# A change to a kernel

A Trainium2 kernel in Tile for eight cores. Each change is traced through the code before it is run; then its result is given, and at the end why.

## The inputs

From the reference program:

~~~python
kernel_name = 'mk_adj_resnorm_d2_adj_r2_957858'
~~~

The reference program's inputs, by name, type and shape, before any split over the cores:

~~~text
x: bfloat16 [16, 512, 512]
adj: bfloat16 [16, 512, 512]
L0_gnn_router_w: bfloat16 [512, 4]
L0_gnn_router_b: bfloat16 [4]
L0_gnn_expert_w: bfloat16 [4, 512, 512]
L0_gnn_bn_gamma: bfloat16 [4, 512]
L0_gnn_bn_beta: bfloat16 [4, 512]
L1_gnn_Wq: bfloat16 [512, 512]
L1_gnn_Wk: bfloat16 [512, 512]
L1_gnn_Wv: bfloat16 [512, 512]
L1_gnn_Wo: bfloat16 [512, 512]
~~~

## The kernel

This version passes the check below. Parts that the changes do not touch are left out, as marked.

~~~python
import contextlib
from collections import deque
import numpy as np
import concourse.bass as bass
from concourse import mybir
from concourse.kernels.custom_comms.operand import get_peer_info
from concourse.libnrt import ArmIdentity
F32 = mybir.dt.float32
BF16 = mybir.dt.bfloat16
I32 = mybir.dt.int32
AF = mybir.ActivationFunctionType
ALU = mybir.AluOpType
AX = mybir.AxisListType
PE = mybir.EngineType.PE
POOL = mybir.EngineType.Pool
ACT = mybir.EngineType.Activation
DVE = mybir.EngineType.DVE
SP = mybir.EngineType.SP
NB = 2
N = 512
D = 512
T = 4
NE = 4
NH = 16
HD = 32
BN_EPS = 1e-5
LN_EPS = 1e-5
LMID = 20.0
LDEV = 60.0
NG = 2 * T + 2
ADJ2 = 225.0
GROUPS = [list(range(8))]
def input_shard_spec():
    return {
        "x": (("core_a", "core_b", "hbm"), None, None),
        "adj": (("core_a", "core_b", "hbm"), None, None),
    }
def kernel(tc, ins, outs):
    nc = tc.nc
    x, adj, out = ins["x"], ins["adj"], outs[0]
    pid = nc.sync.partition_id()
    ident_np = np.eye(128, dtype=np.float32)
    sel_np = np.zeros((128, 16), np.float32)
# ... lines 44 to 46 left out
    sel_np[8:16, 9] = 1.0
    sel_np[:, 10:14] = np.arange(4)[None, :]
    ident_d = nc.inline_tensor(ident_np, "ident_f32")
    sel_d = nc.inline_tensor(sel_np, "sel_f32")
    pa_of = {}
    for k in range(128):
        a = ArmIdentity(k, n=128)
        pa_of[a.logical] = a.pa
    with contextlib.ExitStack() as st:
        cp = st.enter_context(tc.sbuf_pool(name="const", bufs=1))
        wp = st.enter_context(tc.sbuf_pool(name="work", bufs=1))
        pp = st.enter_context(tc.sbuf_pool(name="probs", bufs=2))
        sp = st.enter_context(tc.sbuf_pool(name="small", bufs=2))
        ps = st.enter_context(tc.psum_pool(name="ps", bufs=5))
        po = st.enter_context(tc.psum_pool(name="po", bufs=2))
        pf = st.enter_context(tc.psum_pool(name="pf", bufs=1))
        def bank(dt=F32):
            return ps.tile([128, 512 if dt == F32 else 1024], dt, name="s", tag="s")
        def olbank(dt=F32):
            return po.tile([128, 512 if dt == F32 else 1024], dt, name="ol", tag="ol")
        def fbank():
            return pf.tile([128, 512], F32, name="f", tag="f")
# ... lines 69 to 72 left out
        xn = [wp.tile([128, T, D], BF16, name=f"xn{b}", tag=f"A{b}") for b in range(NB)]
        an = [wp.tile([128, T, N], BF16, name=f"an{b}", tag=f"B{b}") for b in range(NB)]
        identf = cp.tile([128, 128], F32, name="identf")
        self32 = cp.tile([128, 16], F32, name="self32")
        rwb = cp.tile([128, T, NE], BF16, name="rwb")
        rbb = cp.tile([128, NE], BF16, name="rbb")
        gb = cp.tile([32, 128], BF16, name="gb")
        wraw = {}
        def load_w(w):
            wraw[w] = wp.tile([128, T, D], BF16, name=f"raw{w}", tag=f"R{w}")
            nc.sync.dma_start(out=wraw[w][:], in_=ins[f"L1_gnn_{w}"][:, :].rearrange("(t p) h -> p t h", p=128))
# ... lines 84 to 100 left out
        warm = cp.tile([128, 512], BF16, name="warm")
        nc.vector.memset(warm[:], 0.0)
        def warm_pe(n, mk=fbank):
            w = mk()
            for _ in range(n):
                nc.tensor.matmul(w[:], lhsT=warm[:, 0:128], rhs=warm[:], start=True, stop=True)
        warm_pe(6)
        ones_f = cp.tile([128, 128], F32, name="ones_f")
        nc.vector.memset(ones_f[:], 1.0)
        ones32 = cp.tile([128, 32], BF16, name="ones32")
        nc.vector.memset(ones32[:], 1.0)
        inv_d = cp.tile([128, 1], BF16, name="inv_d")
        nc.vector.memset(inv_d[:], 1.0 / D)
        eps = cp.tile([128, 1], F32, name="eps")
        nc.vector.memset(eps[:], LN_EPS)
        identb = cp.tile([128, 128], BF16, name="identb")
        nc.vector.tensor_copy(identb[:], identf[:])
        rwf = cp.tile([128, T, NE], F32, name="rwf")
        nc.vector.tensor_copy(rwf[:], rwb[:])
        def rsqrt_ln(dst, src):
            nc.scalar.activation(dst, src, AF.Ln, bias=eps[:])
        def rsqrt_exp(dst):
            nc.scalar.activation(dst, dst, AF.Exp, scale=-0.5)
        def rsqrt_eps(dst, src):
            rsqrt_ln(dst, src)
            rsqrt_exp(dst)
        xT = [wp.tile([128, T, N], BF16, name=f"xT{b}", tag=f"X{b}") for b in range(NB)]
        aT = [wp.tile([128, T, N], BF16, name=f"aT{b}", tag=f"D{b}") for b in range(NB)]
        eT = [wp.tile([128, T, N], BF16, name=f"eT{b}") for b in range(NB)]
        oT = [wp.tile([128, T, N], BF16, name=f"oT{b}", tag=f"Z{b}") for b in range(NB)]
        tT = [wp.tile([128, T, N], BF16, name=f"tT{b}", tag=f"F{b}") for b in range(NB)]
        wsel = [wp.tile([128, T, D], BF16, name=f"wsel{b}", tag=f"C{b}") for b in range(NB)]
        ST = cp.tile([128, NB, T, 2], F32, name="ST")
        xs = cp.tile([128, NB, T], F32, name="xs")
        sc = cp.tile([1, NB, NE], F32, name="sc")
        oh1 = cp.tile([1, NB, NE], F32, name="oh1")
        oh = cp.tile([128, NB, NE], F32, name="oh")
        idx = cp.tile([1, NB], I32, name="idx")
        iota = self32[:, 10:14]
        def transpose4(src, outs_, t_outer):
            order = [(t, h) for t in range(T) for h in range(T)] if t_outer else [(t, h) for h in range(T) for t in range(T)]
            for t, h in order:
                nc.tensor.transpose(
                    outs_[h][:, t * 128 : (t + 1) * 128], src[:, t, h * 128 : (h + 1) * 128], identb[:]
                )
        def x_transpose(b):
            tps = [bank(BF16), olbank(BF16), olbank(BF16), bank(BF16)]
            transpose4(xn[b], tps, False)
            for h in range(T):
                nc.scalar.activation(xT[b][:, h, :], tps[h][:, 0:512], AF.Copy, accum_out=xs[:, b, h : h + 1])
        def adj_transpose(b):
            tps = [bank(BF16), olbank(BF16), bank(BF16), olbank(BF16)]
            transpose4(an[b], tps, b == 0)
            for m in range(T):
                if m % 2 and b == 0:
                    nc.scalar.activation(aT[b][:, m, :], tps[m][:, 0:512], AF.Copy)
                else:
                    nc.vector.tensor_copy(aT[b][:, m, :], tps[m][:, 0:512])
        def route(b):
# ... lines 160 to 167 left out
            mx = sp.tile([1, 1], F32, name="mx")
            nc.vector.tensor_reduce(mx[:], sc[:, b, :], axis=AX.X, op=ALU.max)
            pen = sp.tile([1, NE], F32, name="pen")
            nc.vector.tensor_scalar(pen[:], sc[:, b, :], mx[:], 4.0, op0=ALU.is_lt, op1=ALU.mult)
            nc.vector.tensor_tensor(pen[:], pen[:], iota[0:1, :], op=ALU.add)
            mi = sp.tile([1, 1], F32, name="mi")
# ... lines 174 to 181 left out
            )
        def agg(b, hs=range(T), extra_dve=None):
            for h in hs:
                tps = bank()
                for m in range(T):
                    nc.tensor.matmul(
                        tps[:], lhsT=xn[b][:, m, h * 128 : (h + 1) * 128], rhs=aT[b][:, m, :],
                        start=m == 0, stop=m == T - 1,
                    )
                nc.vector.tensor_copy(tT[b][:, h, :], tps[:])
                if extra_dve:
                    extra_dve(h)
        def expert(b, extra_act=None, extra_dve=None):
            for k in range(T):
# ... lines 196 to 201 left out
                bs = sp.tile([128, 6], F32, name="bs")
# ... lines 203 to 209 left out
        rsw = {w: cp.tile([128, T], F32, name=f"rs{w}") for w in ("Wq", "Wk", "Wv")}
        def row_mean(w, t):
            junk = sp.tile([128, D], BF16, name="junk")
            nc.scalar.activation(junk[:], wraw[w][:, t, :], AF.Copy, scale=1.0 / D, accum_out=rsw[w][:, t : t + 1])
        def center(w, t):
            nc.vector.tensor_scalar(wraw[w][:, t, :], wraw[w][:, t, :], rsw[w][:, t : t + 1], None, op0=ALU.subtract)
        goodp = cp.tile([128, NG], F32, name="goodp")
        lacc = cp.tile([128, 256], F32, name="lacc")
        nc.gpsimd.memset(lacc[:], 0.0)
        aq = [wp.tile([128, 7, 1, N], BF16, name=f"aq{b}", tag=f"G{3 + b}") for b in range(NB)]
        def adj_square(b):
            for m in range(T):
                nc.gpsimd.tensor_tensor(aq[b][:, m, 0, :], aT[b][:, m, :], aT[b][:, m, :], op=ALU.mult)
        def adj_guard():
            f = fbank()
            for b in range(NB):
                for m in range(T):
                    for t in range(T):
                        nc.tensor.matmul(
                            f[:, b * T + t : b * T + t + 1], lhsT=aq[b][:, m, 0, t * 128 : (t + 1) * 128],
                            rhs=ones32[:, 0:1], start=b == 0 and m == 0 and t == 0,
                            stop=b == NB - 1 and m == T - 1 and t == T - 1,
                        )
            arow = cp.tile([128, 2 * T], F32, name="arow")
            nc.vector.tensor_copy(arow[:], f[:, 0 : 2 * T])
            nc.vector.tensor_scalar(goodp[:, 0 : 2 * T], arow[:], ADJ2, None, op0=ALU.is_le)
            nc.vector.scalar_tensor_tensor(
                goodp[:, 0 : 2 * T], arow[:], 0.0, goodp[:, 0 : 2 * T], op0=ALU.is_gt, op1=ALU.mult
            )
        def exp_adj(b):
            for h in range(2):
                nc.scalar.activation(eT[b][:, 2 * h : 2 * h + 2], aT[b][:, 2 * h : 2 * h + 2], AF.Exp, scale=2.0)
# ... lines 242 to 260 left out
        def gsel_compute():
# ... lines 262 to 264 left out
            for b in range(NB):
                gtmp = sp.tile([128, 2, T, NE], F32, name="gtmp")
# ... lines 267 to 273 left out
        gbT = cp.tile([128, 2, NE, T], F32, name="gbT")
        gsel = cp.tile([128, 2, NB, T], F32, name="gsel")
# ... lines 276 to 280 left out
        ohs = cp.tile([16, NE], F32, name="ohs")
        nc.vector.tensor_scalar(ohs[:], oh[0:16, 0, :], self32[0:16, 8:9], None, op0=ALU.mult)
        nc.vector.scalar_tensor_tensor(ohs[:], oh[0:16, 1, :], self32[0:16, 9:10], ohs[:], op0=ALU.mult, op1=ALU.add)
        oha = cp.tile([128, NE], F32, name="oha")
        with tc.collective(replica_groups=GROUPS, shared_outs=[oha[:]], sems=1) as cc:
            (recv,) = cc.sems
            inc = cc.remote_dma_broadcast_einops(oha[:], ohs[:], remote_sem=recv, repeat="R p f -> S (R p) f")
            cc.wait_inc(recv, inc, acquire=[oha[:]])
        expert(0, extra_act=lambda k: row_mean("Wv", k), extra_dve=lambda k: center("Wk", k))
        expert(1, extra_dve=lambda k: k < 1 and center("Wv", k))
        wT = {w: wp.tile([128, T, D], BF16, name=f"wT{w}") for w in ("Wq", "Wk", "Wv", "Wo")}
        def transpose_w(w, act=(1, 3), tiles=range(T)):
            for h in tiles:
                tp = bank(BF16)
                for t in range(T):
                    nc.tensor.transpose(tp[:, t * 128 : (t + 1) * 128], wraw[w][:, t, h * 128 : (h + 1) * 128], identb[:])
                if h in act:
                    nc.scalar.activation(wT[w][:, h, :], tp[:, 0:512], AF.Copy)
                else:
                    nc.vector.tensor_copy(wT[w][:, h, :], tp[:, 0:512])
        transpose_w("Wo", act=range(T))
        sq = cp.tile([128, NB, T], F32, name="sq")
# ... lines 303 to 306 left out
        stm = cp.tile([16, 128], F32, name="stm")
        nc.vector.tensor_copy(stm[:], sps[0:16, 0:128])
        sta = cp.tile([128, 128], F32, name="sta")
        with tc.collective(replica_groups=GROUPS, shared_outs=[sta[:]], sems=1) as cc:
            (recv,) = cc.sems
            inc = cc.remote_dma_broadcast_einops(sta[:], stm[:], remote_sem=recv, repeat="R p f -> S (R p) f")
            cc.wait_inc(recv, inc, acquire=[sta[:]])
        match = cp.tile([128, NB], F32, name="match")
        mtmp = cp.tile([128, NB, NE], F32, name="mtmp")
# ... lines 316 to 320 left out
        cps = olbank()
        nc.tensor.matmul(cps[:, 0:NB], lhsT=ones_f[:], rhs=match[:], start=True, stop=True)
        for t in range(1, T):
            center("Wv", t)
        transpose_w("Wk")
        cnt = cp.tile([128, NB], F32, name="cnt")
        rcnt = cp.tile([128, NB], F32, name="rcnt")
        nc.vector.tensor_scalar(cnt[:], cps[:, 0:NB], 0.125, 1.0 / N, op0=ALU.mult, op1=ALU.max)
        nc.vector.reciprocal(rcnt[:], cnt[:])
        nc.vector.tensor_tensor(match[:], match[:], rcnt[:], op=ALU.mult)
        selm = cp.tile([128, NB, 8], F32, name="selm")
# ... lines 332 to 336 left out
        transpose_w("Wv")
        pst = olbank()
        nc.tensor.matmul(pst[:, 0:16], lhsT=sta[:], rhs=selm[:].rearrange("p b c -> p (b c)"), start=True, stop=True)
        mv = pst[:, 0:16].rearrange("p (b t s) -> p b t s", b=NB, s=2)
        m2 = cp.tile([128, NB, T], F32, name="m2")
        mean = cp.tile([128, NB, T], F32, name="mean")
        nc.vector.tensor_copy(mean[:], mv[:, :, :, 0])
        nc.vector.tensor_tensor(m2[:], mv[:, :, :, 0], mean[:], op=ALU.mult)
        nc.vector.tensor_tensor(m2[:], mv[:, :, :, 1], m2[:], op=ALU.subtract)
        av = cp.tile([128, NB, T], F32, name="av")
        bv = cp.tile([128, NB, T], F32, name="bv")
        rsqrt_eps(av[:], m2[:])
        nc.vector.tensor_tensor(av[:], av[:], gsel[:, 0], op=ALU.mult)
        nc.vector.tensor_tensor(bv[:], mean[:], av[:], op=ALU.mult)
        nc.vector.tensor_tensor(bv[:], gsel[:, 1], bv[:], op=ALU.subtract)
        adj_guard()
        warm_pe(8, bank)
        chunks = [(0, 0, 2), (0, 2, 2), (1, 0, 2), (1, 2, 1), (1, 3, 1)]
        G = []
        ob = [wp.tile([128, T, D], BF16, name=f"ob{b}", tag=["RWv", "RWo"][b]) for b in range(NB)]
        oTn = [wp.tile([128, T, N], BF16, name=f"oTn{b}", tag=["RWq", "RWk"][b]) for b in range(NB)]
        zT = [wp.tile([128, T, N], BF16, name=f"zT{b}", tag=f"F{b}") for b in range(NB)]
        zs = [wp.tile([128, T, N], BF16, name=f"zs{b}", tag=f"C{b}") for b in range(NB)]
        qT = [wp.tile([128, T, N], BF16, name=f"qT{b}", tag=f"A{b}") for b in range(NB)]
        kT = [wp.tile([128, T, N], BF16, name=f"kT{b}", tag=f"B{b}") for b in range(NB)]
        V = [wp.tile([128, T, D], BF16, name=f"V{b}", tag=f"D{b}") for b in range(NB)]
        rstd = [cp.tile([128, T], F32, name=f"rstd{b}") for b in range(NB)]
        zq = {}
        ys = {}
        def y_tile(b, k):
            y = ys[b, k] = sp.tile([128, N], BF16, name="y", bufs=4)
            nc.scalar.activation(y[:], oT[b][:, k, :], AF.Relu, scale=av[:, b, k : k + 1], bias=bv[:, b, k : k + 1])
        zqt = wp.tile([128, 7, 2, N], BF16, name="zq", tag="G2")
        zq[0], zq[1] = zqt[:, 0:T, 0], zqt[:, 0:T, 1]
        def y_tile2(b, k, eng):
            y = ys[b, k] = sp.tile([128, N], BF16, name="y", bufs=4)
            eng.tensor_scalar(
                y[:], oT[b][:, k, :], av[:, b, k : k + 1], bv[:, b, k : k + 1], op0=ALU.mult, op1=ALU.add
            )
            eng.tensor_scalar_max(y[:], y[:], 0.0)
        def z_tile(b, k, eng, eng2):
            eng.tensor_tensor(zT[b][:, k, :], ys.pop((b, k))[:], xT[b][:, k, :], op=ALU.add)
            if eng2 is not None:
                eng2.tensor_tensor(zq[b][:, k, :], zT[b][:, k, :], zT[b][:, k, :], op=ALU.mult)
        def stats_mm(b, f, ks=range(T), first=True, last=True):
            for k in ks:
                for t in range(T):
                    for i, src in enumerate((zT[b], zq[b])):
                        nc.tensor.matmul(
                            f[:, 2 * t + i : 2 * t + i + 1], lhsT=src[:, k, t * 128 : (t + 1) * 128],
                            rhs=inv_d[:], start=first and k == ks[0] and t == 0 and i == 0,
                            stop=last and k == ks[-1] and t == T - 1 and i == 1,
                        )
        mzs, vzs = {}, {}
        def stats_dve(b, f):
            mz = f[:, 0 : 2 * T].rearrange("p (t i) -> p t i", i=2)
            mc = mzs[b] = cp.tile([128, T], F32, name=f"mz{b}")
            nc.vector.tensor_copy(mc[:], mz[:, :, 0])
            vz = vzs[b] = cp.tile([128, T], F32, name=f"vz{b}")
            nc.vector.tensor_tensor(vz[:], mz[:, :, 0], mc[:], op=ALU.mult)
            nc.vector.tensor_tensor(vz[:], mz[:, :, 1], vz[:], op=ALU.subtract)
        rbc = [wp.tile([128, N], F32, name=f"rbc{b}")[:] for b in range(NB)]
        late = cp.tile([128, 256], F32, name="late")[:]
        def bcast_mm(b, f):
            for t in range(T):
                nc.tensor.transpose(
                    f[:, t * 128 : (t + 1) * 128], rstd[b][:, t : t + 1].to_broadcast([128, 128]), identf[:]
                )
        def bcast_post(b, f):
            nc.vector.tensor_copy(rbc[b], f[:])
        def zscale(b):
            for k in range(T):
                nc.gpsimd.tensor_tensor(zs[b][:, k, :], zT[b][:, k, :], rbc[b], op=ALU.mult)
        def qk_mm(b, d, w, f):
            for h in range(T):
                nc.tensor.matmul(
                    f[:], lhsT=wT[w][:, h, d * 128 : (d + 1) * 128], rhs=zT[b][:, h, :], start=h == 0, stop=h == T - 1
                )
        def qk_post(b, d, w, f, rb=None, n=slice(0, N)):
            dst = qT if w == "Wq" else kT
            nc.vector.tensor_tensor(dst[b][:, d, n], f[:, n], (rbc[b] if rb is None else rb)[:, n], op=ALU.mult)
        def v_mm(b, t, f):
            for h in range(T):
                nc.tensor.matmul(
                    f[:], lhsT=zT[b][:, h, t * 128 : (t + 1) * 128], rhs=wT["Wv"][:, h, :], start=h == 0, stop=h == T - 1
                )
        def v_post(b, t, f):
            nc.vector.tensor_scalar(V[b][:, t, :], f[:], rstd[b][:, t : t + 1], None, op0=ALU.mult)
        def wo_mm(b, t, f, ds=range(T), first=True, last=True):
            for d in ds:
                nc.tensor.matmul(
                    f[:], lhsT=oTn[b][:, d, t * 128 : (t + 1) * 128], rhs=wT["Wo"][:, d, :],
                    start=first and d == ds[0], stop=False if not last else d == ds[-1],
                )
        def res_mm(b, t, f):
            for k in range(T):
                nc.tensor.matmul(
                    f[:, k * 128 : (k + 1) * 128], lhsT=zs[b][:, k, t * 128 : (t + 1) * 128], rhs=identb[:],
                    start=k == 0, stop=False,
                )
        lnv = {}
        def ln_copy(b, t, f):
            z2 = lnv[b, t] = sp.tile([128, D], F32, name="z2"), sp.tile([128, 3], F32, name="mvt")
            nc.vector.tensor_copy(z2[0][:], f[:])
        def ln_stats(b, t, src=None):
            z2, mvt = lnv[b, t]
            bs = sp.tile([128, 6], F32, name="lbs")
            nc.vector.bn_stats(bs[:], z2[:])
            nc.vector.bn_aggr(mvt[:, 0:2], bs[:])
        def ln_act(b, t):
            mvt = lnv[b, t][1]
            rsqrt_eps(mvt[:, 2:3], mvt[:, 1:2])
        def ln_out(b, t):
            z2, mvt = lnv.pop((b, t))
            nc.vector.tensor_scalar(
                ob[b][:, t, :], z2[:], mvt[:, 0:1], mvt[:, 2:3], op0=ALU.subtract, op1=ALU.mult
            )
        outv = out[:, :, :].rearrange("(r b) (t p) c -> b p r t c", b=NB, p=128)
        def send(i, cc, recv=None):
            recv = cc.sems[i] if recv is None else recv
            g = G[i]
            b, t0, nt = chunks[i]
            for arm in tc.SwitchCoreId([POOL], n=128):
                r = arm.logical % 8
                base = arm.logical - r
                root = pa_of[base]
                if r == 0:
                    total = 0
                    for s in range(1, 8):
                        total += get_peer_info(pa_of[base + s], root).peer_dma_mask.bit_count()
                    cc.wait_entry_barrier(synchronizes=[g[:]])
                    cc.wait_inc(recv, total, acquire=[g[:]])
                else:
                    info = get_peer_info(arm.pa, root)
                    cc.remote_dma(
                        g[:, r - 1].rearrange("p t c -> p (t c)"),
                        ob[b][:, t0 : t0 + nt, :].rearrange("p t c -> p (t c)"),
                        remote_sem=recv, pid=info.peer_pid, routing_id=info.peer_routing_id,
                        dma_engine_mask=info.peer_dma_mask,
                    )
            nc.sync.dma_start(out=outv[b, :, 0, t0 : t0 + nt], in_=ob[b][:, t0 : t0 + nt, :], cond=pid == 0)
            for t in range(nt):
                nc.sync.dma_start(out=outv[b, :, 1:8, t0 + t], in_=g[:, :, t], cond=pid == 0)
        plan, early, dve_jobs, act_jobs = {}, {}, {}, {}
        def run_pe(g):
            if g not in plan:
                warm_pe(2)
            for mm, post, mk in plan.pop(g, []):
                f = mk()
                mm(f)
                early.setdefault(g, []).append(lambda post=post, f=f: post(f, g))
        def run(jobs, g):
            for fn in jobs.pop(g, []):
                fn()
        def unit(g, mm, post, mk=fbank):
            plan.setdefault(g, []).append((mm, post, mk))
        def qk_unit(g, b, d, w, mk=fbank):
            unit(g, lambda f: qk_mm(b, d, w, f), lambda f, g: qk_post(b, d, w, f), mk)
        def v_unit(g, b, t, mk=fbank):
            unit(g, lambda f: v_mm(b, t, f), lambda f, g: v_post(b, t, f), mk)
        def act_rsqrt(g, dst, src):
            act_jobs.setdefault((g, 1), []).append(lambda: rsqrt_ln(dst, src))
            act_jobs.setdefault((g, 2), []).append(lambda: rsqrt_exp(dst))
        def wo_unit(g, b, t):
            def mm(f):
                res_mm(b, t, f)
                wo_mm(b, t, f, first=False)
            def post(f, g):
                ln_copy(b, t, f)
                dve_jobs.setdefault(g, []).append(lambda: ln_stats(b, t))
                mvt = lnv[b, t][1]
                act_rsqrt(g + 1, mvt[:, 2:3], mvt[:, 1:2])
                def finish():
                    ln_out(b, t)
                    for i, (cb, t0, nt) in enumerate(chunks):
                        if (cb, t0 + nt - 1) == (b, t):
                            send(i, opened[0])
                dve_jobs.setdefault(g + 1, []).append(finish)
            unit(g, mm, post)
        groups = []
        for b, n0, nw in ((0, 0, 256), (0, 256, 256), (1, 0, 256), (1, 256, 128), (1, 384, 128)):
            for q in range(T):
                for m0 in range(0, T, 512 // nw):
                    groups.append((b, n0, nw, q, range(m0, m0 + 512 // nw)))
        p2s, ols = {}, {}
        def scores(g):
            b, n0, nw, q, ms = groups[g]
            tiles = [bank() for _ in range(4)]
            for i, m in enumerate(ms):
                for j in range(4):
                    nc.tensor.matmul(
                        tiles[j][:, i * nw : (i + 1) * nw],
                        lhsT=kT[b][32 * j : 32 * j + 32, q, m * 128 : (m + 1) * 128],
                        rhs=qT[b][32 * j : 32 * j + 32, q, n0 : n0 + nw],
                        start=True, stop=True,
                    )
            return tiles
        def probs(g, tiles):
            b, n0, nw, q, ms = groups[g]
            nm = len(ms)
            p = pp.tile([128, 4, nm, nw], BF16, name="p", bufs=2)
            p2 = pp.tile([128, 4, nm, nw], BF16, name="p2", bufs=3)
            for j in range(4):
# ... lines 540 to 542 left out
                if j % 2:
                    for i in range(0, nm, 2):
                        nc.vector.tensor_tensor(
                            p2[:, j - 1 : j + 1, i : i + 2], p[:, j - 1 : j + 1, i : i + 2],
                            eT[b][:, ms[0] + i : ms[0] + i + 2, n0 : n0 + nw].unsqueeze(1).to_broadcast([128, 2, 2, nw]),
                            op=ALU.mult,
                        )
                run(act_jobs, (g, j))
                if j == 1:
                    run(early, g)
            p2s[g] = p2
        def pv(g):
            b, n0, nw, q, ms = groups[g]
            if ms[0] == 0:
                ols[b, n0, q] = olbank()
            ol = ols[b, n0, q]
            p2 = p2s.pop(g)
            for i, m in enumerate(ms):
                for j in range(4):
                    h = 4 * q + j
                    nc.tensor.matmul(
                        ol[32 * j : 32 * j + 32, 0:nw], lhsT=V[b][:, m, h * 32 : h * 32 + 32], rhs=p2[:, j, i, :],
                        start=m == 0, stop=False,
                    )
                for j in range(4):
                    nc.tensor.matmul(
                        ol[32 * j : 32 * j + 32, nw : 2 * nw], lhsT=ones32[:], rhs=p2[:, j, i, :],
                        start=False, stop=m == T - 1,
                    )
        def ends_block(g):
            return 0 <= g and groups[g][4][-1] == T - 1
        lns = {}
        def norm_ln(g):
            b, n0, nw, q, ms = groups[g]
            ol = ols[b, n0, q]
            ln = sp.tile([128, nw], F32, name="ln", bufs=4)[:]
            if g >= len(groups) - 2:
                ln = late[:, (g % 2) * 128 : (g % 2 + 1) * 128]
            lns[g] = ln, sp.tile([128, nw], F32, name="lr")
            nc.scalar.activation(ln, ol[:, nw : 2 * nw], AF.Ln, scale=float(np.exp(-LMID)))
        def norm_exp(g):
            ln, lr = lns[g]
            nc.scalar.activation(lr[:], ln, AF.Exp, scale=-1.0)
        def norm_mul(g):
            b, n0, nw, q, ms = groups[g]
            ol = ols.pop((b, n0, q))
            ln, lr = lns.pop(g)
            nc.vector.scalar_tensor_tensor(
                oTn[b][:, q, n0 : n0 + nw], ol[:, 0:nw], float(np.exp(-LMID)), lr[:], op0=ALU.mult, op1=ALU.mult
            )
            if g >= len(groups) - 2:
                return
            l4 = sp.tile([128, nw], F32, name="l4", bufs=2)
            nc.gpsimd.tensor_tensor(l4[:], ln, ln, op=ALU.mult)
            nc.gpsimd.tensor_tensor(l4[:], l4[:], l4[:], op=ALU.mult)
            nc.gpsimd.tensor_tensor(lacc[:, 0:nw], lacc[:, 0:nw], l4[:], op=ALU.add)
        flag = cp.tile([1, NG], F32, name="flag")
        flags = cp.tile([1, 8, NG], F32, name="flags")
        nbad = cp.tile([1, 1], I32, name="nbad")
        def flag_send(cc):
            lmx = sp.tile([128, 2], F32, name="lmx")
            nc.vector.tensor_reduce(lmx[:, 0:1], lacc[:], axis=AX.X, op=ALU.max)
            nc.vector.tensor_tensor(late, late, late, op=ALU.mult)
            nc.vector.tensor_reduce(lmx[:, 1:2], late, axis=AX.X, op=ALU.max)
            nc.vector.tensor_scalar(goodp[:, NG - 2 : NG - 1], lmx[:, 0:1], LDEV**4, None, op0=ALU.is_le)
            nc.vector.tensor_scalar(goodp[:, NG - 1 : NG], lmx[:, 1:2], LDEV**2, None, op0=ALU.is_le)
            f = fbank()
            nc.tensor.matmul(f[0:1, 0 : NG], lhsT=ones_f[:, 0:1], rhs=goodp[:], start=True, stop=True)
            nc.vector.tensor_copy(flag[:], f[0:1, 0 : NG])
            return cc.remote_dma_broadcast_einops(
                flags[:], flag[:], remote_sem=cc.sems[len(G)], repeat="R p f -> S p R f"
            )
        def flag_recv(cc, inc):
            cc.wait_inc(cc.sems[len(G)], inc, acquire=[flags[:]])
            total = sp.tile([1, 1], F32, name="total")
            nc.vector.tensor_reduce(total[:], flags[:].rearrange("p r f -> p (r f)"), axis=AX.X, op=ALU.add)
            nc.vector.tensor_scalar(nbad[:], total[:], -1.0, 8.0 * 128 * (NG), op0=ALU.mult, op1=ALU.add)
        def slow_path():
            scale = float(D) ** -0.5
            for b in range(NB):
                ad = wp.tile([128, T, N], BF16, name=f"ad{b}", tag=f"eT{b}")
                nc.sync.dma_start(out=ad[:], in_=adj[b].rearrange("(t p) m -> p t m", p=128))
                for t in range(T):
                    rows = slice(t * 128, (t + 1) * 128)
                    for q in range(T):
                        ol = olbank()
                        for j in range(4):
                            h = 4 * q + j
                            sps_ = bank()
                            nc.tensor.matmul(
                                sps_[:], lhsT=qT[b][32 * j : 32 * j + 32, q, rows], rhs=kT[b][32 * j : 32 * j + 32, q, :],
                                start=True, stop=True,
                            )
                            a = sp.tile([128, N], F32, name="slow_a", tag="z2")
# ... lines 637 to 639 left out
                            mm = sp.tile([128, 4], F32, name="slow_m")
                            nc.vector.tensor_reduce(mm[:, 0:1], a[:], axis=AX.X, op=ALU.max)
                            nc.vector.tensor_reduce(mm[:, 1:2], a[:], axis=AX.X, op=ALU.min)
                            nc.vector.tensor_scalar(mm[:, 2:3], mm[:, 0:1], 0.0, None, op0=ALU.is_gt)
                            nc.vector.scalar_tensor_tensor(
                                mm[:, 2:3], mm[:, 1:2], 0.0, mm[:, 2:3], op0=ALU.is_lt, op1=ALU.max
                            )
                            nc.vector.tensor_scalar(mm[:, 1:2], mm[:, 0:1], -2.0, None, op0=ALU.mult)
                            nc.scalar.activation(a[:], a[:], AF.Exp, scale=2.0, bias=mm[:, 1:2], accum_out=mm[:, 3:4])
                            nc.vector.reciprocal(mm[:, 3:4], mm[:, 3:4])
                            nc.vector.tensor_tensor(mm[:, 3:4], mm[:, 3:4], mm[:, 2:3], op=ALU.mult)
                            pn = sp.tile([128, N], BF16, name="slow_p", tag="y", bufs=4)
                            nc.vector.tensor_scalar(pn[:], a[:], mm[:, 3:4], None, op0=ALU.mult)
                            pt = bank(BF16)
                            for m in range(T):
# ... lines 655 to 657 left out
                            pT = sp.tile([128, N], BF16, name="slow_pT", tag="junk")
# ... lines 659 to 665 left out
                for t in range(T):
                    f = fbank()
                    res_mm(b, t, f)
                    wo_mm(b, t, f, first=False)
                    ln_copy(b, t, f)
                    ln_stats(b, t)
                    ln_act(b, t)
                    ln_out(b, t)
            for first, count in ((0, 2), (2, 3)):
                with tc.collective(
                    replica_groups=GROUPS, shared_outs=[g[:] for g in G[first : first + count]], sems=count,
                    alternate_barrier_sems=True,
                ) as cc:
                    for i in range(count):
                        send(first + i, cc, cc.sems[i])
        col = contextlib.ExitStack()
        opened = []
        for k in range(3):
            y_tile(0, k)
        y_tile2(0, 3, nc.vector)
        fk, fq, f = olbank(), olbank(), fbank()
        def square(k):
            nc.scalar.activation(zq[0][:, k, :], zT[0][:, k, :], AF.Square)
        def kq0_mm(k):
            for w, dst in (("Wk", fk), ("Wq", fq)):
                nc.tensor.matmul(dst[:], lhsT=wT[w][:, k, 0:128], rhs=zT[0][:, k, :], start=k == 3, stop=k == 2)
        z_tile(0, 3, nc.vector, nc.gpsimd)
        z_tile(0, 0, nc.vector, nc.vector)
        y_tile(1, 0)
        z_tile(0, 1, nc.vector, None)
        square(1)
        y_tile(1, 1)
# ... lines 698 to 700 left out
        kq0_mm(0)
        stats_mm(0, f, [0], last=False)
        kq0_mm(1)
        stats_mm(0, f, [3, 1], first=False, last=False)
        stats_mm(0, f, [2], first=False)
        kq0_mm(2)
        stats_dve(0, f)
# ... lines 708 to 712 left out
        fk1 = fbank()
        qk_mm(0, 1, "Wk", fk1)
        lo, hi = slice(0, 256), slice(256, 512)
        nc.scalar.activation(rbc[0][:, lo], fb[:, lo], AF.Copy)
        nc.scalar.activation(V[0][:, 0, :], fv0[:], AF.Copy, scale=rstd[0][:, 0:1])
        nc.scalar.activation(rbc[0][:, hi], fb[:, hi], AF.Copy)
        qk_post(0, 0, "Wk", fk, n=lo)
        qk_post(0, 0, "Wq", fq, n=lo)
        s0 = scores(0)
        qk_post(0, 0, "Wk", fk, n=hi)
        qk_post(0, 1, "Wk", fk1)
        early[0] = [lambda: qk_post(0, 0, "Wq", fq, n=hi)]
        y_tile2(1, 3, nc.gpsimd)
        for k in range(T):
            z_tile(1, k, nc.gpsimd, nc.gpsimd)
        zscale(0)
        def stats_post(f, g):
            stats_dve(1, f)
            act_jobs.setdefault((g + 1, 0), []).append(lambda: rsqrt_ln(rstd[1][:], vzs[1][:]))
            act_jobs.setdefault((g + 1, 1), []).append(lambda: rsqrt_exp(rstd[1][:]))
        v_unit(0, 0, 1)
        qk_unit(0, 0, 1, "Wq", olbank)
        v_unit(1, 0, 2)
        qk_unit(2, 0, 2, "Wk")
        v_unit(2, 0, 3, olbank)
        qk_unit(3, 0, 2, "Wq")
        qk_unit(4, 0, 3, "Wk")
        qk_unit(5, 0, 3, "Wq")
        unit(6, lambda f: stats_mm(1, f), stats_post)
        v_unit(7, 1, 0)
        unit(8, lambda f: bcast_mm(1, f), lambda f, g: bcast_post(1, f))
        dve_jobs[9] = [lambda: zscale(1)]
        v_unit(9, 1, 1)
        wo_unit(10, 0, 0)
        wo_unit(11, 0, 1)
        qk_unit(12, 1, 0, "Wk")
        qk_unit(13, 1, 0, "Wq")
        qk_unit(14, 1, 1, "Wk")
        qk_unit(15, 1, 1, "Wq")
        v_unit(16, 1, 2)
        v_unit(17, 1, 3)
        qk_unit(18, 1, 2, "Wk")
        qk_unit(19, 1, 2, "Wq")
        qk_unit(20, 1, 3, "Wk")
        qk_unit(21, 1, 3, "Wq")
        wo_unit(22, 0, 2)
        wo_unit(24, 0, 3)
        wo_unit(26, 1, 0)
        wo_unit(27, 1, 1)
        wo_unit(30, 1, 2)
        last = len(groups) - 1
        for g in range(last + 1):
            if g == 10:
                for i, (_, _, nt) in enumerate(chunks):
                    G.append(wp.tile([128, 7, nt, D], BF16, name=f"G{i}"))
                cc = col.enter_context(
                    tc.collective(
                        replica_groups=GROUPS, shared_outs=[*(g_[:] for g_ in G), flags[:]], sems=len(G) + 1,
                        alternate_barrier_sems=True,
                    )
                )
                opened.append(cc)
            tiles = scores(g) if g else s0
            if g >= 2:
                pv(g - 2)
            run_pe(g)
            done = ends_block(g - 2)
            if done:
                act_jobs.setdefault((g, 1), []).append(lambda: norm_ln(g - 2))
                act_jobs.setdefault((g, 2), []).append(lambda: norm_exp(g - 2))
            probs(g, tiles)
            if done:
                norm_mul(g - 2)
            run(dve_jobs, g)
        assert not plan and not early and not act_jobs and not dve_jobs
        pv(last - 1)
        norm_ln(last - 1)
        norm_exp(last - 1)
        norm_mul(last - 1)
        tail = bank()
        res_mm(1, 3, tail)
        wo_mm(1, 3, tail, ds=range(0, 2), first=False, last=False)
        pv(last)
        norm_ln(last)
        wo_mm(1, 3, tail, ds=range(2, 3), first=False, last=False)
        norm_exp(last)
        norm_mul(last)
        wo_mm(1, 3, tail, ds=range(3, 4), first=False)
        lnv[1, 3] = tail, sp.tile([128, 3], F32, name="mvt")
        ln_stats(1, 3)
        ln_act(1, 3)
        ln_out(1, 3)
        flag_inc = flag_send(cc)
        send(4, cc)
        flag_recv(cc, flag_inc)
        col.close()
        ms.close()
        bad = nc.values_load(nbad[:], min_val=0, max_val=8 * 128 * (NG))
        with tc.If(bad > 0):
            slow_path()
~~~

## The check

Each version is built for the chip and then run in the instruction-level simulator with its race detector on. The run must end, and the outputs must be finite and agree with the reference within bounds. A version can fail by a data race, a semaphore race, a deadlock, NaN or inf, wrong values, a read of memory that it has not written, or a refusal by the build. The simulator fills memory that was never written with NaN and refuses most reads of bytes that still belong to an earlier tile. Tile gives a tile its slot at its first write; tiles of one tag take their slots in the order in which the code first writes them, while other ready work may be reordered; a deadlock over slots is found when the kernel is built.

## Change 1, to the kernel above

~~~diff
--- before.py
+++ after.py
@@ -25,8 +25,8 @@
 HD = 32
 BN_EPS = 1e-5
 LN_EPS = 1e-5
-LMID = 20.0
-LDEV = 60.0
+LMID = 10.0
+LDEV = 50.0
 NG = 2 * T + 2
 ADJ2 = 225.0
 GROUPS = [list(range(8))]
@@ -216,7 +216,7 @@
         goodp = cp.tile([128, NG], F32, name="goodp")
         lacc = cp.tile([128, 256], F32, name="lacc")
         nc.gpsimd.memset(lacc[:], 0.0)
-        aq = [wp.tile([128, 7, 1, N], BF16, name=f"aq{b}", tag=f"G{3 + b}") for b in range(NB)]
+        aq = [wp.tile([128, 7, 1 + b, N], BF16, name=f"aq{b}", tag=["G3", "G2"][b]) for b in range(NB)]
         def adj_square(b):
             for m in range(T):
                 nc.gpsimd.tensor_tensor(aq[b][:, m, 0, :], aT[b][:, m, :], aT[b][:, m, :], op=ALU.mult)
@@ -351,7 +351,11 @@
         nc.vector.tensor_tensor(bv[:], gsel[:, 1], bv[:], op=ALU.subtract)
         adj_guard()
         warm_pe(8, bank)
-        chunks = [(0, 0, 2), (0, 2, 2), (1, 0, 2), (1, 2, 1), (1, 3, 1)]
+        full = slice(0, D)
+        chunks = [
+            (0, 0, 2, full), (0, 2, 2, full), (1, 0, 2, full), (1, 2, 1, full),
+            (1, 3, 1, slice(0, 256)), (1, 3, 1, slice(256, 512)),
+        ]
         G = []
         ob = [wp.tile([128, T, D], BF16, name=f"ob{b}", tag=["RWv", "RWo"][b]) for b in range(NB)]
         oTn = [wp.tile([128, T, N], BF16, name=f"oTn{b}", tag=["RWq", "RWk"][b]) for b in range(NB)]
@@ -446,38 +450,48 @@
         def ln_act(b, t):
             mvt = lnv[b, t][1]
             rsqrt_eps(mvt[:, 2:3], mvt[:, 1:2])
-        def ln_out(b, t):
-            z2, mvt = lnv.pop((b, t))
-            nc.vector.tensor_scalar(
-                ob[b][:, t, :], z2[:], mvt[:, 0:1], mvt[:, 2:3], op0=ALU.subtract, op1=ALU.mult
+        def ln_out(b, t, eng, cols=slice(0, D), pop=True):
+            z2, mvt = lnv.pop((b, t)) if pop else lnv[b, t]
+            eng.tensor_scalar(
+                ob[b][:, t, cols], z2[:, cols], mvt[:, 0:1], mvt[:, 2:3], op0=ALU.subtract, op1=ALU.mult
             )
         outv = out[:, :, :].rearrange("(r b) (t p) c -> b p r t c", b=NB, p=128)
-        def send(i, cc, recv=None):
-            recv = cc.sems[i] if recv is None else recv
+        def send(i, cc, recv):
             g = G[i]
-            b, t0, nt = chunks[i]
+            b, t0, nt, cols = chunks[i]
+            for arm in tc.SwitchCoreId([POOL], n=128):
+                r = arm.logical % 8
+                root = pa_of[arm.logical - r]
+                if r == 0:
+                    cc.wait_entry_barrier(synchronizes=[g[:]])
+                else:
+                    info = get_peer_info(arm.pa, root)
+                    dst, src = g[:, r - 1], ob[b][:, t0 : t0 + nt, cols]
+                    if nt > 1:
+                        dst, src = dst.rearrange("p t c -> p (t c)"), src.rearrange("p t c -> p (t c)")
+                    else:
+                        dst, src = dst[:, 0], src[:, 0]
+                    cc.remote_dma(
+                        dst, src, remote_sem=recv, pid=info.peer_pid, routing_id=info.peer_routing_id,
+                        dma_engine_mask=info.peer_dma_mask,
+                    )
+            nc.sync.dma_start(
+                out=outv[b, :, 0, t0 : t0 + nt, cols], in_=ob[b][:, t0 : t0 + nt, cols], cond=pid == 0
+            )
+        def receive(which, cc, recv):
             for arm in tc.SwitchCoreId([POOL], n=128):
                 r = arm.logical % 8
                 base = arm.logical - r
-                root = pa_of[base]
                 if r == 0:
                     total = 0
                     for s in range(1, 8):
-                        total += get_peer_info(pa_of[base + s], root).peer_dma_mask.bit_count()
-                    cc.wait_entry_barrier(synchronizes=[g[:]])
-                    cc.wait_inc(recv, total, acquire=[g[:]])
-                else:
-                    info = get_peer_info(arm.pa, root)
-                    cc.remote_dma(
-                        g[:, r - 1].rearrange("p t c -> p (t c)"),
-                        ob[b][:, t0 : t0 + nt, :].rearrange("p t c -> p (t c)"),
-                        remote_sem=recv, pid=info.peer_pid, routing_id=info.peer_routing_id,
-                        dma_engine_mask=info.peer_dma_mask,
-                    )
-            nc.sync.dma_start(out=outv[b, :, 0, t0 : t0 + nt], in_=ob[b][:, t0 : t0 + nt, :], cond=pid == 0)
-            for t in range(nt):
-                nc.sync.dma_start(out=outv[b, :, 1:8, t0 + t], in_=g[:, :, t], cond=pid == 0)
-        plan, early, dve_jobs, act_jobs = {}, {}, {}, {}
+                        total += get_peer_info(pa_of[base + s], pa_of[base]).peer_dma_mask.bit_count()
+                    cc.wait_inc(recv, total * len(which), acquire=[G[i][:] for i in which])
+            for i in which:
+                b, t0, nt, cols = chunks[i]
+                for t in range(nt):
+                    nc.sync.dma_start(out=outv[b, :, 1:8, t0 + t, cols], in_=G[i][:, :, t], cond=pid == 0)
+        plan, early, dve_jobs, act_jobs, rx_jobs = {}, {}, {}, {}, {}
         def run_pe(g):
             if g not in plan:
                 warm_pe(2)
@@ -507,17 +521,23 @@
                 mvt = lnv[b, t][1]
                 act_rsqrt(g + 1, mvt[:, 2:3], mvt[:, 1:2])
                 def finish():
-                    ln_out(b, t)
-                    for i, (cb, t0, nt) in enumerate(chunks):
+                    ln_out(b, t, nc.vector if g >= 28 else nc.gpsimd)
+                    cc = opened[0]
+                    for i, (cb, t0, nt, _) in enumerate(chunks):
                         if (cb, t0 + nt - 1) == (b, t):
-                            send(i, opened[0])
+                            send(i, cc, cc.sems[i])
+                            rx_jobs.setdefault(min(g + 4, len(groups)), []).append(lambda: receive([i], cc, cc.sems[i]))
                 dve_jobs.setdefault(g + 1, []).append(finish)
             unit(g, mm, post)
         groups = []
-        for b, n0, nw in ((0, 0, 256), (0, 256, 256), (1, 0, 256), (1, 256, 128), (1, 384, 128)):
+        for q in range(T):
+            for n0 in (0, 256):
+                for m0 in (0, 2):
+                    groups.append((0, n0, 256, q, range(m0, m0 + 2)))
+        for n0, nw in ((0, 256), (256, 128), (384, 128)):
             for q in range(T):
                 for m0 in range(0, T, 512 // nw):
-                    groups.append((b, n0, nw, q, range(m0, m0 + 512 // nw)))
+                    groups.append((1, n0, nw, q, range(m0, m0 + 512 // nw)))
         p2s, ols = {}, {}
         def scores(g):
             b, n0, nw, q, ms = groups[g]
@@ -594,18 +614,19 @@
                 return
             l4 = sp.tile([128, nw], F32, name="l4", bufs=2)
             nc.gpsimd.tensor_tensor(l4[:], ln, ln, op=ALU.mult)
-            nc.gpsimd.tensor_tensor(l4[:], l4[:], l4[:], op=ALU.mult)
             nc.gpsimd.tensor_tensor(lacc[:, 0:nw], lacc[:, 0:nw], l4[:], op=ALU.add)
         flag = cp.tile([1, NG], F32, name="flag")
         flags = cp.tile([1, 8, NG], F32, name="flags")
         nbad = cp.tile([1, 1], I32, name="nbad")
+        lmx = cp.tile([128, 2], F32, name="lmx")
+        def flag_reduce(i):
+            if i == 0:
+                nc.vector.tensor_reduce(lmx[:, 0:1], lacc[:], axis=AX.X, op=ALU.max)
+                nc.vector.tensor_tensor(late, late, late, op=ALU.mult)
+            else:
+                nc.vector.tensor_reduce(lmx[:, 1:2], late, axis=AX.X, op=ALU.max)
+                nc.vector.tensor_scalar(goodp[:, NG - 2 : NG], lmx[:], LDEV**2, None, op0=ALU.is_le)
         def flag_send(cc):
-            lmx = sp.tile([128, 2], F32, name="lmx")
-            nc.vector.tensor_reduce(lmx[:, 0:1], lacc[:], axis=AX.X, op=ALU.max)
-            nc.vector.tensor_tensor(late, late, late, op=ALU.mult)
-            nc.vector.tensor_reduce(lmx[:, 1:2], late, axis=AX.X, op=ALU.max)
-            nc.vector.tensor_scalar(goodp[:, NG - 2 : NG - 1], lmx[:, 0:1], LDEV**4, None, op0=ALU.is_le)
-            nc.vector.tensor_scalar(goodp[:, NG - 1 : NG], lmx[:, 1:2], LDEV**2, None, op0=ALU.is_le)
             f = fbank()
             nc.tensor.matmul(f[0:1, 0 : NG], lhsT=ones_f[:, 0:1], rhs=goodp[:], start=True, stop=True)
             nc.vector.tensor_copy(flag[:], f[0:1, 0 : NG])
@@ -670,14 +691,11 @@
                     ln_copy(b, t, f)
                     ln_stats(b, t)
                     ln_act(b, t)
-                    ln_out(b, t)
-            for first, count in ((0, 2), (2, 3)):
-                with tc.collective(
-                    replica_groups=GROUPS, shared_outs=[g[:] for g in G[first : first + count]], sems=count,
-                    alternate_barrier_sems=True,
-                ) as cc:
-                    for i in range(count):
-                        send(first + i, cc, cc.sems[i])
+                    ln_out(b, t, nc.vector)
+            with tc.collective(replica_groups=GROUPS, shared_outs=[g[:] for g in G], sems=1) as cc:
+                for i in range(len(G)):
+                    send(i, cc, cc.sems[0])
+                receive(range(len(G)), cc, cc.sems[0])
         col = contextlib.ExitStack()
         opened = []
         for k in range(3):
@@ -731,40 +749,28 @@
             act_jobs.setdefault((g + 1, 0), []).append(lambda: rsqrt_ln(rstd[1][:], vzs[1][:]))
             act_jobs.setdefault((g + 1, 1), []).append(lambda: rsqrt_exp(rstd[1][:]))
         v_unit(0, 0, 1)
-        qk_unit(0, 0, 1, "Wq", olbank)
         v_unit(1, 0, 2)
-        qk_unit(2, 0, 2, "Wk")
-        v_unit(2, 0, 3, olbank)
-        qk_unit(3, 0, 2, "Wq")
-        qk_unit(4, 0, 3, "Wk")
-        qk_unit(5, 0, 3, "Wq")
+        v_unit(2, 0, 3)
+        qk_unit(3, 0, 1, "Wq")
+        qk_unit(4, 0, 2, "Wk")
+        qk_unit(5, 0, 2, "Wq")
         unit(6, lambda f: stats_mm(1, f), stats_post)
-        v_unit(7, 1, 0)
+        qk_unit(7, 0, 3, "Wk")
         unit(8, lambda f: bcast_mm(1, f), lambda f, g: bcast_post(1, f))
         dve_jobs[9] = [lambda: zscale(1)]
-        v_unit(9, 1, 1)
-        wo_unit(10, 0, 0)
-        wo_unit(11, 0, 1)
-        qk_unit(12, 1, 0, "Wk")
-        qk_unit(13, 1, 0, "Wq")
-        qk_unit(14, 1, 1, "Wk")
-        qk_unit(15, 1, 1, "Wq")
-        v_unit(16, 1, 2)
-        v_unit(17, 1, 3)
-        qk_unit(18, 1, 2, "Wk")
-        qk_unit(19, 1, 2, "Wq")
-        qk_unit(20, 1, 3, "Wk")
-        qk_unit(21, 1, 3, "Wq")
-        wo_unit(22, 0, 2)
-        wo_unit(24, 0, 3)
-        wo_unit(26, 1, 0)
-        wo_unit(27, 1, 1)
-        wo_unit(30, 1, 2)
+        qk_unit(9, 0, 3, "Wq")
+        for t in range(T):
+            v_unit(10 + t, 1, t)
+        for d in range(T):
+            qk_unit(14 + 2 * d, 1, d, "Wk")
+            qk_unit(15 + 2 * d, 1, d, "Wq")
+        for g, b, t in ((22, 0, 0), (23, 0, 1), (24, 0, 2), (25, 0, 3), (26, 1, 0), (28, 1, 1), (30, 1, 2)):
+            wo_unit(g, b, t)
         last = len(groups) - 1
         for g in range(last + 1):
             if g == 10:
-                for i, (_, _, nt) in enumerate(chunks):
-                    G.append(wp.tile([128, 7, nt, D], BF16, name=f"G{i}"))
+                for i, (_, _, nt, cols) in enumerate(chunks):
+                    G.append(wp.tile([128, 7, nt, cols.stop - cols.start], BF16, name=f"G{i}"))
                 cc = col.enter_context(
                     tc.collective(
                         replica_groups=GROUPS, shared_outs=[*(g_[:] for g_ in G), flags[:]], sems=len(G) + 1,
@@ -784,6 +790,7 @@
             if done:
                 norm_mul(g - 2)
             run(dve_jobs, g)
+            run(rx_jobs, g)
         assert not plan and not early and not act_jobs and not dve_jobs
         pv(last - 1)
         norm_ln(last - 1)
@@ -801,9 +808,15 @@
         lnv[1, 3] = tail, sp.tile([128, 3], F32, name="mvt")
         ln_stats(1, 3)
         ln_act(1, 3)
-        ln_out(1, 3)
+        flag_reduce(0)
+        run(rx_jobs, last + 1)
+        for i in (4, 5):
+            ln_out(1, 3, nc.vector, chunks[i][3], pop=False)
+            send(i, cc, cc.sems[i])
+        flag_reduce(1)
         flag_inc = flag_send(cc)
-        send(4, cc)
+        for i in (4, 5):
+            receive([i], cc, cc.sems[i])
         flag_recv(cc, flag_inc)
         col.close()
         ms.close()
~~~

### Trace

1. Hunks in order.
 - `LMID`, `LDEV` go to 10 and 50.
 - `aq` moves to tags `G3` and `G2`, with `aq1` shaped [128,7,2,512].
 - `chunks` grows to six 4-tuples with a column slice; chunk (1,3) is cut in two halves.
 - `ln_out` takes an engine, columns and `pop`.
 - `send` loses its `wait_inc` and the peer output DMAs; a new `receive` holds them. `rx_jobs` is new.
 - `finish` calls `send` and queues `receive`.
 - `groups` for batch 0 is reordered to q-outer.
 - The guard sums squares, not fourth powers; `lmx` moves to `cp`; `flag_reduce` is new.
 - `slow_path` uses one collective with one semaphore.
 - Units are rescheduled; `G` has six tiles; the tail sends two halves.

2. Space and slots of the `G` tags. Before, `G3` and `G4` were 7*512*2 = 7168 bytes each. Now `G3` is 7168, and `G4` and `G5` are 7*256*2 = 3584 each, so the sum is unchanged. Tag `G2` is 14336 bytes throughout, held in turn by `aq1`, `zqt` and chunk 2's tile. Does `aq1` outlive the first write of `zqt`? Its last reader is the matmul in `adj_guard()`, written before `z_tile(0, 3, nc.vector, nc.gpsimd)`. The slot is released in code order.

3. Batch 0 groups. Group g has q = g//4, so g 0-3 is q 0, 4-7 is q 1, 8-11 is q 2, 12-15 is q 3.
 - `scores(2)` needs `qT` columns 256-511: `early[0]` writes them in `probs(0)`.
 - `scores(4)` needs d=1: `Wk` was written before the loop, `Wq` in unit 3.
 - `scores(8)` needs units 4 and 5; `scores(12)` needs units 7 and 9.
 - `pv(1)` is issued at g=3 and reads `V` tiles 2 and 3, written by units 1 and 2.
 Each post runs in `probs` of its own g, ahead of the next `scores`. These producers all precede their readers.

4. Batch 1 groups are 16-23 (width 256), 24-27 and 28-31 (width 128); the count is still 32. `rstd[1]` is finished in `probs(7)`, `rbc[1]` in unit 8, and `zs[1]` in job 9. Units 10-13 write `V[1]` before `pv(16)` at g=18. Units 14 and 15 feed `scores(16)`, 16/17 feed 18, 18/19 feed 20, and 20/21 feed 22. `wo_unit(22,0,0)` needs group 15, normalised at g=17; `wo_unit(26,1,0)` needs group 23, normalised at g=25; `wo_unit(30,1,2)` needs group 27, normalised at g=29. All are in time.

5. `ln_out` on GpSimd. Does it touch PSUM, which the Trainium skill's PSUM page denies to GpSimd? For units 22-26 `z2` is the SBUF tile copied out by `ln_copy`. The tail, whose `z2` is the PSUM bank `tail`, passes `nc.vector`. With two `z2` slots, the tile written at g=22 is read at the end of g=23 and is rewritten at g=24. No reader is left behind.

6. Guard. `flag_reduce(0)` runs after `norm_exp(last)`, so squaring `late` in place follows its last use. `lmx` columns 0 and 1 are written before `goodp[:, NG - 2 : NG]` is formed. A sum of squares held to `LDEV**2` bounds each term by 50. The `Exp` scaling in `probs` is partly left out, and nothing rests on it here.

7. Sends by hand. The post of unit g queues `finish` under g+1:
 - chunk 0 ends at (0,1): unit 23, `finish` at g=24.
 - chunk 1 ends at (0,3): unit 25, `finish` at g=26.
 - chunk 2 ends at (1,1): unit 28, `finish` at g=29.
 - chunk 3 ends at (1,2): unit 30, `finish` at g=31.
 `send(i, cc, cc.sems[i])` is called inside the loop, so it uses the current i. Sends 0-3 go to semaphores 0-3. For nt=1, `dst[:, 0]` and `src[:, 0]` are both [128, 256] or [128, 512]; shapes agree.

8. Receives. The queue key is `min(g + 4, len(groups))`: 27, 29, 32 and 32. What i does the queued function see? The line is `append(lambda: receive([i], cc, cc.sems[i]))`, with no default argument. The loop `for i, (cb, t0, nt, _) in enumerate(chunks)` has no `break`, so it ends with i = 5, and the lambda reads the variable i of that `finish` call only when `run(rx_jobs, g)` calls it. Another lambda in the code binds by default, `lambda post=post, f=f`; this one does not. Thus all four queued calls are `receive([5], cc, cc.sems[5])`.

9. Consequence on the root core. Let W be `total` for the seven peers. The waits traced on `cc.sems[5]` are:
 - g=27: `wait_inc(sems[5], W, acquire=[G[5]])`
 - g=29: the same
 - `run(rx_jobs, last + 1)`: the same twice
 - final loop `for i in (4, 5)`: once for 5.
 That is five waits for an increase of W, 5W in all. The increments come from `send(5)` alone, called once in the tail: W. Semaphores 0-3 get W each and have no wait.

10. Could the first wait already be fatal? The root's Pool stops at g=27, yet the peers' arms in `receive` are empty when r != 0, so peers may run on to `send(5)` and supply the first W, unless a peer's send needs a later step of the root. The second wait, at g=29, then needs another W that no instruction produces. The Pool queue is strict FIFO per the Trainium skill's PSUM page, so the root's later Pool work, among it `lacc` updates and the last entry barriers, stays behind that wait. The root never reaches the end.

11. Other reading: if `wait_inc` were met again by the same count, the output DMAs would still be `outv[1, :, 1:8, 3, 256:512]` from `G[5]` four times over, and the peers' rows for chunks 0-3 would never be written. So no meaning of the wait rescues the version. The `assert` line does not examine `rx_jobs`, but all its keys are run anyway.

12. Slow path: `receive(range(len(G)), cc, cc.sems[0])` waits W*6 for six sends on one semaphore. That count agrees and the list is built directly, so the late binding does not reach it.

13. Weighing. The new schedule, slots and space hold. The one fault is the late-bound i in `finish`: five waits on semaphore 5 against one set of increments, certain on every schedule. The forecast is a hang on the root core's Pool queue, at the latest at the second wait. A refusal by the builder over semaphores 0-3 that nobody waits on, or missing outputs, are the lesser possibilities.

Verdict before the run: it deadlocks (chance of passing: 3 in 100).

### Result

The version deadlocked.

~~~text
concourse.bass_interp.DeadlockException: Deadlock detected!
 Core 2 deadlocked waiting for Sem110 (DVE_88), sem=269 is_ge 271 in instruction I-3624
 Core 2 deadlocked waiting for Sem110 (DVE_88), sem=269 is_ge 271 in instruction I-3625
~~~

## Trying a fix

Step 8 found the fault, the late-bound `i`. Core 2's I-3624 and I-3625 need `DVE_88` at 271, it stands at 269: likely `nbad` loads, two `flag_recv` operations short, awaiting the root's flags. `wait_inc` holds no Pool; the root likely sticks at `G[5]`'s entry barrier, behind its premature reads.

~~~diff
--- before.py
+++ after.py
@@ -527,5 +527,5 @@
                         if (cb, t0 + nt - 1) == (b, t):
                             send(i, cc, cc.sems[i])
-                            rx_jobs.setdefault(min(g + 4, len(groups)), []).append(lambda: receive([i], cc, cc.sems[i]))
+                            rx_jobs.setdefault(min(g + 4, len(groups)), []).append(lambda i=i: receive([i], cc, cc.sems[i]))
                 dve_jobs.setdefault(g + 1, []).append(finish)
             unit(g, mm, post)
~~~

Binding `i` when the job is queued makes the four receives name chunks 0 to 3, each after its own send. With the final loop every semaphore is announced once for the count its send supplies, and `G[5]` is read only after its entry barrier. No tile or semaphore is added. The risk left is a hidden fault in the rewritten slow path, whose six sends share one semaphore, or in the moved schedule. Chance of passing: 85 in 100.

The patched version passed the check.

The run confirms that binding `i` lets the version finish with right outputs; it was not run on a chip. It does not show the slow path's rewritten sends to be sound if `bad` is 0, nor the likely chain through the entry barrier. The patch cures the fault by restoring receives 0 to 3. It gives up nothing of the change, and no other printed lambda shows the slip.

## Why change 1 failed

The deciding rule is a settled tool fact: `wait_inc` executes nothing by default, and this core's later accesses to the acquired buffer wait for the count. The announcement therefore holds no engine by itself, but a later read or write of the buffer waits for the count, and here the `outv` DMAs that read `G[5]` come next.

Before the change the wait and those DMAs stood inside `send`, next to the chunk's own transfer and using its current `i`, so no queued function could name another chunk.

A chip would hang too, since the code never supplies 2W; this was not run.

The trace in hindsight. The forecast of the trace was right. Step 8 decided it, by reading i as 5 in all four calls; step 9's count, 5W announced against W supplied, also holds. The patched version changes only that binding and passes.

Step 10 is false: "The root's Pool stops at g=27" and "stays behind that wait". `wait_inc` holds no engine; the `outv` DMAs reading `G[5]` wait on the sync queue, and the Pool is likely held only at chunk 5's entry barrier. Step 13 repeats this in "a hang on the root core's Pool queue, at the latest at the second wait".

The first result settles the doubt in step 13: the build accepted semaphores 0-3 without waits, and the run deadlocked. Step 4 is wrong in one need: `wo_unit(22,0,0)` reads only columns 0-127 of `oTn[0]`, so it needs group 13, normalised at g=15, and group 15 is needed first by the unit for (0,2) at g=24. Its conclusion that all are in time still holds. Step 6 set aside the left-out `probs` lines; nothing here rests on them.

To carry over. When a change defers a receive into a lambda queued from a loop, check that the index still has the right value when the lambda runs, and that each announced count has its own send, written before the first later access to the acquired buffer.
